# A change to a kernel

A Trainium2 kernel in raw Bass. Each change is traced through the code before it is run; then its result is given, and at the end why.

## The inputs

The reference program's inputs, by name, type and shape:

~~~text
x: float32 [6250, 256]
src: int32 [200000]
dst: int32 [200000]
edge_weight: float32 [200000]
L0_gnn_W1: float32 [256, 64]
L0_gnn_b1: float32 [64]
L0_gnn_W2: float32 [64, 32]
L0_gnn_b2: float32 [32]
L0_gnn_Wd1: float32 [32, 64]
L0_gnn_bd1: float32 [64]
L0_gnn_Wd2: float32 [64, 256]
L0_gnn_bd2: float32 [256]
L0_ffn_Wr: float32 [256, 8]
L0_ffn_W1s: float32 [256, 1024]
L0_ffn_b1s: float32 [1024]
L0_ffn_W2s: float32 [1024, 256]
L0_ffn_b2s: float32 [256]
L0_ffn_W1p: float32 [8, 256, 1024]
L0_ffn_b1p: float32 [8, 1024]
L0_ffn_W2p: float32 [8, 1024, 256]
L0_ffn_b2p: float32 [8, 256]
~~~

## The kernel

This version passes the check below. Parts that the changes do not touch are left out, as marked.

~~~python
import concourse.bass as bass
from concourse import mybir
from contextlib import ExitStack
def gnn_moe_kernel(nc, x, src, dst, ew, gw1, gb1, gw2, gb2, wd1, bd1, wd2, bd2,
                   wr, w1s, b1s, w2s, b2s, w1p, b1p, w2p, b2p, out):
    f32, i32, u32, f32r = mybir.dt.float32, mybir.dt.int32, mybir.dt.uint32, mybir.dt.float32r
    ALU, ACT, AX = mybir.AluOpType, mybir.ActivationFunctionType, mybir.AxisListType
    P = 128
    N, D = x.shape
    E = src.shape[0]
    H, L = gw2.shape
    NE = wr.shape[1]
    F = w1s.shape[1]
    KD, KF = D // P, F // P
    NB = -(-N // P)
    NP = NB * P
    LASTB = N - (NB - 1) * P
    UC, UD = 8, 16
    UA = 5
    P2 = P // 2
    NH = NP // P2
    NTILE = -(-E // (P * 2 * UD)) * 2 * UD
    RB = -(-NTILE // P)
# ... lines 24 to 30 left out
    EPS = 1e-5
    g1_dram = nc.dram_tensor("g1_table", (NP, H), f32).ap()
    g2_dram = nc.dram_tensor("g2_table", (NP, L), f32).ap()
    span_dram = nc.dram_tensor("span_scratch", (2, RB * P // UC), i32).ap()
    UT = 2 * P
# ... lines 36 to 38 left out
    with ExitStack() as ctx:
        graph = ExitStack()
        def sb(name, shape, dt=f32):
            return ctx.enter_context(nc.sbuf_tensor(name, shape, dt))
        def sbg(name, shape, dt=f32):
# ... lines 44 to 49 stand in the diff
        tri = sb("tri", [P, P])
        ones = sb("ones", [P, P])
        ident = sb("ident", [P, P])
        valid = sb("valid", [P, 1])
        mv = sb("mv", [P, NB, 2])
        rstd = sb("rstd", [P, NB])
# ... lines 56 to 62 left out
        xT = normal.enter_context(nc.sbuf_tensor("xT", [P, KD, NP], f32))
# ... lines 64 to 66 left out
        acc = sbg("acc", [P, NB * H])
        def acc_of(C):
            return acc[:, 0:NB * C].rearrange("p (b c) -> p b c", c=C)
        dis = sbg("dis", [P, NB])
        stat = sbg("stat", [P, NB, 6])
        tmp = sbg("tmp", [P, NB])
        half = sbg("half", [P, NB])
# ... lines 74 to 84 stand in the diff
        with ExitStack() as c1:
            rows = [c1.enter_context(nc.sbuf_tensor(f"rows{k}", [P, RB, P], f32)) for k in range(3)]
            irow = c1.enter_context(nc.sbuf_tensor("irow", [P, RB, P], i32))
            mm = c1.enter_context(nc.sbuf_tensor("mm", [P, 2, RB], f32))
            mmg = c1.enter_context(nc.sbuf_tensor("mmg", [RB, 2, P // UC], f32))
            mmi = c1.enter_context(nc.sbuf_tensor("mmi", [RB, 2, P // UC], i32))
            q4 = c1.enter_context(nc.sbuf_tensor("q4", [1, 2, RB * P // UC], i32))
            q4f = c1.enter_context(nc.sbuf_tensor("q4f", [1, 2, NG], f32))
            nvf = c1.enter_context(nc.sbuf_tensor("nvf", [1, 2, NG], f32))
            dsti = c1.enter_context(nc.sbuf_tensor("dsti", [P, NTILE], i32))
# ... lines 95 to 100 stand in the diff
            block = c1.enter_context(nc.Block())
            RBF = FULL // P
            RR = FULL - RBF * P
            xb = x[0:(NB - 1) * P, :].rearrange("(b p) d -> p b d", p=P)
            @block.sync
            def _(sp):
# ... lines 107 to 110 left out
                sp.wait_ge(s_pad, 1)
                load(irow, dst, s_dst)
                sp.wait_ge(s_pad, 2)
# ... lines 114 to 130 stand in the diff
                pool.memset(ones[:, :], 1.0)
                pool.memset(half[:, :], -0.5)
                pool.memset(zer[:, :], 0.0)
# ... lines 134 to 138 left out
                pool.affine_select(out=tri[:, :], in_=tri[:, :], compare_op=ALU.is_gt, fill=0.0,
                                   base=0, pattern=[[1, P]], channel_multiplier=-1)
                pool.affine_select(out=valid[:, :], in_=valid[:, :], compare_op=ALU.is_ge, fill=0.0,
# ... lines 142 to 147 stand in the diff
                def link(ins):
# ... lines 149 to 157 stand in the diff
                v.tensor_reduce(mm[:, 0, :], rows[1][:, :, :], AX.X, ALU.min)
                v.tensor_reduce(mm[:, 1, :], rows[1][:, :, :], AX.X, ALU.max).then_inc(s_mm, 1)
                v.wait_ge(s_ew, 48)
                v.wait_ge(s_src, 48)
                v.tensor_copy(rows[0][:, :, :], irow[:, :, :]).then_inc(s_conv, 1)
# ... lines 163 to 168 left out
                for b0 in range(0, RB, 4):
                    for a in range(3):
                        k += 1
# ... lines 172 to 177 stand in the diff
                before, more = nvf[:, 0, :], nvf[:, 1, :]
                first, last = q4f[:, 0, :], q4f[:, 1, :]
                link(v.tensor_copy(spans[:, 0, :], first))
                link(v.tensor_scalar(spans[:, 1, :], last, 1.0, None, ALU.add))
# ... lines 182 to 185 left out
                link(v.tensor_scalar(spans[:, 2, :], before, float(NB), None, ALU.add))
                d = edges[:, 1, 0:NTILE]
                link(v.tensor_copy(dsti[:, :], d))
                link(v.tensor_scalar(dsti[:, :], dsti[:, :], P2.bit_length() - 1, None, ALU.arith_shift_right))
# ... lines 190 to 205 stand in the diff
                pe.wait_ge(s_mm, 1)
                pe.transpose(bank[0][0:RB, 0:P], mm[:, 0, :], ident[:, :])
                pe.transpose(bank[0][0:RB, P:2 * P], mm[:, 1, :], ident[:, :]).then_inc(s_mmt, 1)
# ... lines 209 to 218 left out
        def edge_pass(name, C, table):
            U = UC
            groups = NG
            with ExitStack() as c:
# ... lines 223 to 233 left out
                def _(act):
                    with nc.scalar.Fori(0, groups // 4) as i:
                        for n in range(4):
                            g = i * 4 + n
                            act.wait_ge(s_pe, g + 1)
                            act.activation(idx[:, n, :], edges[:, 0, bass.ds(g * U, U)], ACT.Copy).then_inc(s_idx, 1)
                            act.wait_ge(s_vec, g + 1)
                            act.activation(cols[:, n % 2, :, :], edges[:, 1:3, bass.ds(g * U, U)], ACT.Copy).then_inc(s_cols, 1)
                @block.gpsimd
                def _(pool):
                    with nc.gpsimd.Fori(0, groups // 4) as i:
                        for n in range(4):
                            pool.wait_ge(s_idx, i * 4 + n + 1)
                            pool.sem_inc(s_mark, 1)
                            for j in range(U):
                                pool.indirect_dma_start(out=msg[:, n, j, :], out_offset=None, in_=table,
                                                        in_offset=bass.IndirectOffsetOnAxis(ap=idx[:, n, j:j + 1], axis=0)).then_inc(s_g[n], 16)
# ... lines 251 to 284 left out
                def _(pe):
# ... lines 286 to 292 left out
                    pe.sem_inc(s_mm[1], 1)
                    pe.sem_inc(s_mm[2], NB + 1)
                    def add(a, n, k):
# ... lines 296 to 299 left out
                    with nc.tensor.Fori(0, groups // 4) as i:
                        for n in range(4):
# ... lines 302 to 304 left out
                            pe.sem_inc(s_mark, 1)
                            pe.wait_ge(s_oh[s], turn + 1)
                            add(first, n, s)
                            with nc.tensor.If(end > first + 1):
                                shift = extra(pe, g)
                                with nc.tensor.Fori(first + 1, end) as a:
                                    pe.wait_ge(s_oh[2], shift + a)
                                    add(a, n, 2)
                                pe.wait_ge(s_mm[2], shift + end)
# ... lines 314 to 373 stand in the diff
                ohl = c.enter_context(nc.sbuf_tensor("onehot_low", [P, 2, UD, P2], f32))
# ... lines 375 to 382 stand in the diff
                    return cols.unsqueeze(2).broadcast_to([P, u, n])
                @block.vector
                def _(v):
                    with nc.vector.Fori(0, NB) as i:
                        for s in range(2):
                            g = i * 2 + s
                            v.wait_ge(s_u, g + 1)
                            v.tensor_tensor(ohl[:, s, :, :], iota[:, 0:P2].unsqueeze(1).broadcast_to([P, UD, P2]),
                                            spread(dst_low[:, bass.ds(g * UD, UD)], UD, P2), ALU.is_equal).then_inc(s_b, 1)
                            v.tensor_tensor(ohh[:, s, 0:UV, :], iota[:, 0:NH].unsqueeze(1).broadcast_to([P, UV, NH]),
                                            spread(dst_high[:, bass.ds(g * UD, UV)], UV, NH), ALU.is_equal).then_inc(s_p, 1)
                @block.gpsimd
                def _(pool):
                    with nc.gpsimd.Fori(0, NB) as i:
# ... lines 397 to 403 stand in the diff
                def _(act):
                    def copy_h(t):
                        act.wait_ge(s_h, t + 1)
                        act.activation(acc[:, bass.ds(t * H, H)], bank[1][:, 0:H], ACT.Copy).then_inc(s_a, 1)
                    def highs(i, s):
                        g = i * 2 + s
                        act.wait_ge(s_u, g + 1)
                        for j in range(UA):
                            last = act.activation(sq[:, s, j, :], iota[:, 0:NH], ACT.Square, bias=dst_neg[:, bass.ds(g * UD + UV + j, 1)])
                        last.then_inc(s_sq, 1)
                        act.wait_ge(s_sq, g + 1)
                        act.activation(ohh[:, s, UV:UD, :], sq[:, s, :, :], ACT.Relu, bias=ones[:, 0:1], scale=-1.0).then_inc(s_pa, 1)
                    act.sem_inc(s_x, 1)
                    act.sem_inc(s_a, 1)
                    def normalise_row(t):
                        act.activation(xn[:, 0, :], xr[:, bass.ds(t, 1), :].rearrange("p a d -> p (a d)"), ACT.Identity,
                                       bias=nmr[:, bass.ds(t, 1)], scale=rstd[:, bass.ds(t, 1)]).then_inc(s_n, 1)
                    def copy_xt(t):
                        act.wait_ge(s_t, t + 1)
                        act.activation(xt[:, :, :], bank[0][:, 0:KD * P].rearrange("p (k c) -> p k c", k=KD), ACT.Copy).then_inc(s_x, 1)
# ... lines 424 to 431 left out
                    highs(NB - 1, 1)
                    copy_xt(NB - 1)
# ... lines 434 to 440 stand in the diff
                        pe.wait_ge(s_p, g + 1)
                        pe.wait_ge(s_pa, g + 1)
                        pe.wait_ge(s_wt1, g + 1)
                        for j in range(UD):
                            last = pe.matmul(bank[7][0:P2, 0:NH], wol[:, s, j, :], ohh[:, s, j, :], start=False, stop=True, skip_group_check=True)
                        last.then_inc(s_u, 1)
                    with nc.tensor.Fori(0, NB) as i:
                        degrees(i, 0)
                        pe.wait_ge(s_n, i + 1)
                        pe.wait_ge(s_x, i + 1)
                        for k in range(KD):
                            last = pe.transpose(bank[0][:, k * P:(k + 1) * P], xn[:, 0, k * P:(k + 1) * P], ident[:, :])
                        last.then_inc(s_t, 1)
                        degrees(i, 1)
# ... lines 455 to 461 stand in the diff
                s_s, s_c = sem("degrees_copied"), sem("degrees_by_block")
                low_high = c.enter_context(nc.sbuf_tensor("degrees", [P2, NH], f32))
                shift = c.enter_context(nc.sbuf_tensor("shift", [P2, P], f32))
                block = c.enter_context(nc.Block())
                @block.tensor
                def _(pe):
                    pe.wait_ge(s_s, 1)
                    for h, place in enumerate((ident[0:P2, :], shift[:, :])):
                        last = pe.matmul(bank[6][:, 0:NB], place, low_high[:, :].rearrange("r (b h) -> r h b", h=2)[:, h, :], start=(h == 0), stop=(h == 1))
                    last.then_inc(s_c, 1)
                @block.vector
                def _(v):
                    v.memset(shift[:, 0:P2], 0.0)
                    v.tensor_copy(shift[:, P2:P], ident[0:P2, 0:P2])
                    v.tensor_copy(low_high[:, :], bank[7][0:P2, 0:NH]).then_inc(s_s, 1)
                    v.wait_ge(s_c, 1)
                    v.tensor_scalar(tmp[:, :], bank[6][:, 0:NB], 1e-12, None, ALU.max).then_inc(s_m, 1)
                    v.tensor_scalar(dis[:, :], bank[6][:, 0:NB], 0.0, None, ALU.is_gt).then_inc(s_v, 1)
                    v.wait_ge(s_p, 1)
                    v.wait_ge(s_v, 1)
                    v.tensor_tensor(dis[:, :], dis[:, :], mv[:, :, 1], ALU.mult).then_inc(s_v, 1)
                    v.wait_ge(s_v, 2)
                    v.tensor_tensor(acc_of(H), acc_of(H), dis[:, :].unsqueeze(2).broadcast_to([P, NB, H]), ALU.mult).then_inc(s_v, 1)
                @block.gpsimd
                def _(pool):
                    pool.wait_ge(s_m, 1)
                    pow_neg_half(pool, mv[:, :, 1], tmp[:, :]).then_inc(s_p, 1)
                @block.sync
                def _(sp):
                    sp.wait_ge(s_v, 3)
                    sp.dma_start(g1_dram.rearrange("(b p) c -> p b c", p=P), acc_of(H)).then_inc(s_d, 16)
                    sp.wait_ge(s_d, 16)
            edge_pass("c1", H, g1_dram)
            hT = xT[:, 0, :]
            def finish_conv(name, C, brow):
                with ExitStack() as c:
                    s_c, s_t, s_e = sem(f"relu_{name}"), sem(f"hT_psum_{name}"), sem(f"hT_{name}")
                    block = c.enter_context(nc.Block())
                    @block.vector
                    def _(v):
                        a = acc_of(C)
                        v.tensor_tensor(a, sums[:, 0:NB * C].rearrange("p (b c) -> p b c", c=C), dis[:, :].unsqueeze(2).broadcast_to([P, NB, C]), ALU.mult).then_inc(s_c, 1)
                        v.wait_ge(s_c, 1)
                        v.tensor_tensor(a, a, brow[:, :].unsqueeze(1).broadcast_to([P, NB, C]), ALU.add).then_inc(s_c, 1)
                        v.wait_ge(s_c, 2)
                        v.tensor_scalar(a, a, 0.0, None, ALU.max).then_inc(s_c, 1)
                    @block.tensor
                    def _(pe):
                        pe.wait_ge(s_c, 3)
                        for q, t0 in enumerate(range(0, NB, 4)):
                            if q >= 2:
                                pe.wait_ge(s_e, q - 1)
                            for t in range(t0, min(t0 + 4, NB)):
                                last = pe.transpose(bank[q % 2][0:C, (t - t0) * P:(t - t0 + 1) * P], acc[:, t * C:(t + 1) * C], ident[:, :])
                            last.then_inc(s_t, 1)
                    @block.scalar
                    def _(act):
                        for q, t0 in enumerate(range(0, NB, 4)):
# ... lines 520 to 527 stand in the diff
                s_d, s_dr, s_y, s_sg, s_x1, s_bn, s_ag, s_var = (sem(w) for w in (
                    "d_psum", "d_relu", "xhat_psum", "sigmoid", "x1", "stats2", "aggregated2", "variance2"))
                s_one, s_pw, s_n, s_t, s_e, s_wr = (sem(w) for w in ("ones_row", "rstd2", "normed2", "transposed2", "xT_ready", "wr_in"))
                sg = c.enter_context(nc.sbuf_tensor("sg", [P, 2, D], f32))
# ... lines 532 to 540 left out
                def _(sp):
                    sp.dma_start(wrt[:, :, :], wr.rearrange("(k p) e -> p k e", p=P)).then_inc(s_wr, 16)
                    load_raw(sp, w1s, w2s, s_raw)
# ... lines 544 to 618 left out
                def _(pool):
                    for g in range(NT):
                        pool.wait_ge(s_var, g + 1)
                        r = slice(g * TS, (g + 1) * TS)
                        pool.tensor_tensor(rstd[:, r], tmp[:, r], half[:, r], ALU.pow).then_inc(s_pw, 1)
        graph.close()
        UPPER, REST_ = 0, 1
# ... lines 626 to 628 left out
        with ExitStack() as c:
# ... lines 630 to 649 left out
            s_w, s_i, s_ch, s_dl, s_wt = sem("ffn_biases_in"), sem("expert_ids"), sem("routerchain"), sem("gap"), sem("topw_set")
            block = c.enter_context(nc.Block())
            @block.sync
            def _(sp):
                sp.dma_start(b1r[0:NE * KF, :], b1p.rearrange("e (k p) -> (e k) p", p=P)).then_inc(s_w, 16)
                sp.dma_start(b1r[NE * KF:(NE + 1) * KF, :], b1s.rearrange("(k p) -> k p", p=P)).then_inc(s_w, 16)
            @block.gpsimd
            def _(pool):
                pool.memset(zer[:, :], 0.0)
                pool.iota(ei[:, :], pattern=[[1, NE]], base=0, channel_multiplier=0).then_inc(s_i, 1)
            @block.tensor
            def _(pe):
                pe.wait_ge(s_w, 32)
                pe.transpose(bank[1][:, 0:(NE + 1) * KF], b1r[:, :], ident[0:(NE + 1) * KF, 0:(NE + 1) * KF]).then_inc(s_bt, 1)
                pe.wait_ge(s_both, 1)
                pe.matmul(bank[2][:, 0:NB * NE], tri[:, :], both[:, :, :].rearrange("p b e -> p (b e)"), start=True, stop=True)
                pe.matmul(bank[3][:, 0:NB * NE], ones[:, :], both[:, :, :].rearrange("p b e -> p (b e)"), start=True, stop=True).then_inc(s_cnt, 1)
            @block.scalar
            def _(act):
                act.wait_ge(s_raw, 32)
                act.activation(w1[:, UPPER, :, :], raw1[:, :, :], ACT.Copy).then_inc(s_split_u, 1)
                act.activation(w2[:, UPPER, :, :], raw2[:, :, :], ACT.Copy).then_inc(s_split_u, 1)
                act.wait_ge(s_dl, 1)
                act.activation(topw[:, :, :], dl[:, :, :], ACT.Sigmoid).then_inc(s_wt, 1)
# ... lines 674 to 676 left out
                def link(ins):
                    n[0] += 1
                    ins.then_inc(s_ch, 1)
                    v.wait_ge(s_ch, n[0])
# ... lines 681 to 722 left out
        class Unit:
# ... lines 724 to 752 left out
            def gelu(self, act, u, e, W=UT):
                for q in range(4):
                    act.wait_ge(self.s_h, u * 4 + q + 1)
# ... lines 756 to 760 left out
                    act.activation(self.h[:, UPPER, q * KQ:(q + 1) * KQ, 0:W], self.g[:, q * KQ:(q + 1) * KQ, 0:W], ACT.Copy).then_inc(self.s_hu, 1)
            def rests(self, v, u, W=UT):
                for q in range(4):
                    v.wait_ge(self.s_hu, u * 4 + q + 1)
                    f = slice(q * KQ, (q + 1) * KQ)
                    v.tensor_tensor(self.h[:, REST_, f, 0:W], self.g[:, f, 0:W], self.h[:, UPPER, f, 0:W].bitcast(f32), ALU.subtract).then_inc(self.s_hr, 1)
        with normal, shared, ExitStack() as c:
            TG1 = 2
            STEPS1 = (NB - 1) // TG1
            assert NB - 1 == TG1 * STEPS1
            b2s_t = c.enter_context(nc.sbuf_tensor("b2s_sb", [P, D], f32))
# ... lines 772 to 778 stand in the diff
            @block.sync
            def _(sp):
                load_raw(sp, w1p[0], w2p[0], s_raw)
                sp.dma_start(b2s_t[:, :], b2s.rearrange("(o d) -> o d", o=1).broadcast_to([P, D])).then_inc(s_b2, 16)
                sp.wait_ge(s_zs, 1)
                for e in range(NE):
                    end = sp.value_load(ends[0:1, e:e + 1], min_val=1, max_val=UMAX)
                    sp.dma_start(x_dram[bass.ds((end - 1) * UT, UT), :].rearrange("(h p) d -> p h d", p=P), zeros[:, :, :]).then_inc(s_z, 16)
                sp.dma_start(x_dram[bass.ds(end * UT, UT), :].rearrange("(h p) d -> p h d", p=P), zeros[:, :, :]).then_inc(s_z, 16)
                with nc.sync.Fori(end, UMAX + 1) as u:
                    sp.dma_start(y_dram[bass.ds(u * UT, UT), :].rearrange("(h p) d -> p h d", p=P), zeros[:, :, :]).then_inc(s_zy, 16)
                sp.wait_ge(s_z, 16 * (NE + 1))
                with nc.sync.Fori(0, end) as u:
                    sp.sem_inc(s_zy, 16)
                sp.wait_ge(s_zy, (UMAX + 1) * 16)
            @block.tensor
            def _(pe):
                pe.sem_inc(sh.s_yd, 1)
                with nc.tensor.Fori(0, STEPS1) as i:
                    sh.up(pe, i, w1)
                    sh.down(pe, i, w2)
                sh.up(pe, STEPS1, w1, P)
                sh.down(pe, STEPS1, w2, P)
            @block.scalar
            def _(act):
                with nc.scalar.Fori(0, STEPS1) as i:
                    sh.gelu(act, i, NE)
                sh.gelu(act, STEPS1, NE, P)
            @block.vector
            def _(v):
                v.memset(zeros[:, :, :], 0.0).then_inc(s_zs, 1)
                def split_x(u, t, W=UT):
# ... lines 811 to 818 stand in the diff
                        v.wait_ge(s_sc[j], i * 32)
                    v.tensor_copy(idx[:, j, :], slots[:, bass.ds(t, 1), :].rearrange("p a k -> p (a k)"))
                    v.tensor_scalar(xn4[:, j, :], xr[:, bass.ds(t, 1), :].rearrange("p a d -> p (a d)"),
                                    mv[:, bass.ds(t, 1), 0:1].rearrange("p a b -> p (a b)"),
                                    rstd[:, bass.ds(t, 1)], ALU.subtract, ALU.mult).then_inc(s_n, 1)
                def add(u, t, W=UT):
# ... lines 825 to 827 left out
                    last.then_inc(s_b, 1)
                    v.wait_ge(s_b, u + 1)
                    v.wait_ge(sh.s_y, u + 1)
# ... lines 831 to 833 left out
                    last.then_inc(sh.s_yd, 1)
# ... lines 835 to 837 left out
                v.wait_ge(s_b2, 16)
# ... lines 839 to 845 left out
                sh.rests(v, STEPS1 - 1)
                split_x(STEPS1, NB - 1, P)
                add(STEPS1 - 1, NB - 3)
                sh.rests(v, STEPS1, P)
# ... lines 850 to 860 stand in the diff
                with nc.gpsimd.Fori(0, STEPS1) as i:
                    for j in range(TG1):
                        scatter(i * TG1 + j, j, P)
                scatter(NB - 1, 0, LASTB)
                for j in range(TG1):
                    pool.wait_ge(s_sc[j], 32 * (STEPS1 + (j == 0)))
        with ExitStack() as c:
            w1 = c.enter_context(nc.sbuf_tensor("w1_parts", [P, 2, 2, KD, F], f32r))
            w2 = c.enter_context(nc.sbuf_tensor("w2_parts", [P, 2, 2, KF, D], f32r))
            b2t = c.enter_context(nc.sbuf_tensor("b2_sb", [P, 2, D], f32))
            xin = c.enter_context(nc.sbuf_tensor("xin", [P, 2, D], f32))
# ... lines 872 to 879 stand in the diff
                return eng.value_load(ends[0:1, e:e + 1], min_val=1, max_val=UMAX)
            def unit(table, u):
                return table[bass.ds(u * UT, UT), :].rearrange("(h p) d -> p h d", p=P)
            @block.gpsimd
            def _(pool):
                def bias(e):
                    pool.dma_start(b2t[:, e % 2, :], b2p[e].rearrange("(o d) -> o d", o=1).broadcast_to([P, D])).then_inc(s_b2[e % 2], 16)
                bias(0)
                pool.wait_ge(s_w[0], 2)
                for e in range(1, NE):
# ... lines 890 to 896 stand in the diff
                        pool.tensor_copy(w[:, e % 2, UPPER, :, :], raw[:, :, :]).then_inc(s_pu, 1)
                        pool.wait_ge(s_pu, 4 * (e - 1) + 2 * k + 1)
                        pool.tensor_tensor(w[:, e % 2, REST_, :, :], raw[:, :, :], w[:, e % 2, UPPER, :, :].bitcast(f32), ALU.subtract).then_inc(s_pu, 1)
                    pool.wait_ge(s_pu, 4 * e)
                    pool.sem_inc(s_w[e % 2], 2)
            @block.sync
            def _(sp):
                sp.dma_start(xin[:, :, :], unit(x_dram, 0)).then_inc(s_xin, 16)
                total = expert_end(sp, NE - 1)
                with nc.sync.Fori(0, total) as u:
                    sp.wait_ge(s_t, u + 1)
                    sp.dma_start(xin[:, :, :], unit(x_dram, u + 1)).then_inc(s_xin, 16)
# ... lines 909 to 915 stand in the diff
                def transposes(n):
                    pe.wait_ge(s_xin, n * 16 + 16)
                    for h in range(2):
                        for k in range(KD):
                            last = pe.transpose(bank[4][:, k * UT + h * P:k * UT + (h + 1) * P], xin[:, h, k * P:(k + 1) * P], ident[:, :])
                    last.then_inc(s_t, 1)
                transposes(0)
                first = 0
                for e in range(NE):
                    s = e % 2
                    end = expert_end(pe, e)
                    pe.wait_ge(s_w[s], 2 * (e // 2 + 1))
# ... lines 928 to 933 left out
            def _(act):
                act.wait_ge(s_raw, 64)
                act.activation(w1[:, 0, UPPER, :, :], raw1[:, :, :], ACT.Copy).then_inc(s_split_u, 1)
                act.activation(w2[:, 0, UPPER, :, :], raw2[:, :, :], ACT.Copy).then_inc(s_split_u, 1)
                first = 0
                for e in range(NE):
                    end = expert_end(act, e)
                    with nc.scalar.Fori(first, end) as u:
                        un.gelu(act, u, e)
                    first = end
            @block.vector
            def _(v):
                v.sem_inc(s_st, 16)
                def take(n):
                    v.wait_ge(s_t, n + 1)
                    rows = bank[4][:, 0:KD * UT].rearrange("p (k c) -> p k c", k=KD)
# ... lines 950 to 954 left out
                v.tensor_tensor(w1[:, 0, REST_, :, :], raw1[:, :, :], w1[:, 0, UPPER, :, :].bitcast(f32), ALU.subtract).then_inc(s_w[0], 1)
                v.tensor_tensor(w2[:, 0, REST_, :, :], raw2[:, :, :], w2[:, 0, UPPER, :, :].bitcast(f32), ALU.subtract).then_inc(s_w[0], 1)
                first = 0
                for e in range(NE):
                    end = expert_end(v, e)
                    v.wait_ge(s_b2[e % 2], 16 * (e // 2 + 1))
                    with nc.vector.Fori(first, end) as u:
                        un.rests(v, u)
                        take(u + 1)
                        v.wait_ge(s_st, u * 16 + 16)
# ... lines 965 to 969 left out
        with ExitStack() as c:
            TG = 8
            STEPS = (NB - 1) // TG
# ... lines 973 to 986 stand in the diff
                with nc.gpsimd.Fori(0, STEPS) as i:
                    for j in range(TG):
                        gather(i * TG + j, j, P)
                gather(NB - 1, 0, LASTB)
            @block.vector
            def _(v):
                def request(t, j):
                    v.tensor_copy(idx[:, j, :], slots[:, bass.ds(t, 1), :].rearrange("p a k -> p (a k)")).then_inc(s_ix, 1)
                def combine(i, j, t, rows=P):
                    v.wait_ge(s_g[j], i * 32 + 32)
                    o = xr[0:rows, bass.ds(t, 1), :].rearrange("p a d -> p (a d)")
                    for k in range(2):
                        w = topw[0:rows, bass.ds(t, 1), k:k + 1].rearrange("p a b -> p (a b)")
                        v.scalar_tensor_tensor(out=o, in0=got[0:rows, j, k, :], scalar=w, in1=o, op0=ALU.mult, op1=ALU.add).then_inc(s_cm, 1)
                        v.wait_ge(s_cm, t * 2 + k + 1)
# ... lines 1002 to 1013 left out
            def _(sp):
                with nc.sync.Fori(0, STEPS) as i:
                    sp.wait_ge(s_cm, i * (2 * TG) + 2 * TG)
                    sp.dma_start(out[bass.ds(i * (TG * P), TG * P), :].rearrange("(b p) d -> p b d", p=P),
                                 xr[:, bass.ds(i * TG, TG), :]).then_inc(s_sv, 16)
                sp.wait_ge(s_cm, 2 * NB)
                sp.dma_start(out[(NB - 1) * P:N, :], xr[0:LASTB, NB - 1, :]).then_inc(s_sv, 16)
                sp.wait_ge(s_sv, 16 * (STEPS + 1))
# ... lines 1022 to 1040 left out
~~~

## The check

Each version is built for the chip and then run in the instruction-level simulator with its race detector on. The run must end, and the outputs must be finite and agree with the reference within bounds. A version can fail by a data race, a semaphore race, a deadlock, NaN or inf, wrong values, a read of memory that it has not written, or a refusal by the build. The simulator fills memory that was never written with NaN and refuses most reads of bytes that still belong to an earlier tile.

## Change 1, to the kernel above

~~~diff
--- before.py
+++ after.py
@@ -44,6 +44,7 @@
             return graph.enter_context(nc.sbuf_tensor(name, shape, dt))
         def sem(name):
             return ctx.enter_context(nc.semaphore(name))
+        s_mark = sem("marks")
         sums = ctx.enter_context(nc.psum_tensor("psum", [P, 8 * 512], f32))
         bank = [sums[:, i * 512:(i + 1) * 512] for i in range(8)]
         xr = sb("xr", [P, NB, D])
@@ -74,11 +75,17 @@
         spans = sbg("spans", [1, 3, NG], i32)
         nmr = sbg("nmr", [P, NB])
         xn = sbg("xn", [P, 2, D])
+        gw1_t = sbg("gw1_sb", [P, KD, H])
+        gw2_t = sbg("gw2_sb", [H, 1, L])
+        b1row = sbg("gb1_sb", [P, H])
+        b2row = sbg("gb2_sb", [P, L])
+        wd1t = sbg("wd1_sb", [L, H])
+        wd2t = sbg("wd2_sb", [H + 1, D])
+        bd1c = sbg("bd1_sb", [H, 1])
         dst_low, dst_high, dst_neg = (xT[:, 0, k * NTILE:(k + 1) * NTILE] for k in range(3))
         def load_raw(eng, a, b, s):
             eng.dma_start(raw1[:, :, :], a.rearrange("(k p) f -> p k f", p=P)).then_inc(s, 16)
             eng.dma_start(raw2[:, :, :], b.rearrange("(k p) d -> p k d", p=P)).then_inc(s, 16)
-        s_mark = sem("marks")
         s_raw, s_split_u, s_split = sem("raw_in"), sem("weights_upper"), sem("weights_split")
         def pow_neg_half(pool, out_, in_):
             return nc.gpsimd.tensor_tensor(out_, in_, half[:, :], ALU.pow)
@@ -95,6 +102,7 @@
             iotai = c1.enter_context(nc.sbuf_tensor("iotai", [P, P + NB], i32))
             zer = c1.enter_context(nc.sbuf_tensor("zer", [1, NG], f32))
             s_pad, s_src, s_dst, s_ew = sem("pad_set"), sem("src_in"), sem("dst_in"), sem("ew_in")
+            s_xb, s_w, s_var, s_r = sem("x_rest_in"), sem("gnn_weights_in"), sem("variance"), sem("rstd1")
             s_x, s_xpad, s_conv, s_id = sem("x_in"), sem("xpad_set"), sem("rows_ready"), sem("consts_set")
             s_tp, s_ev, s_mm, s_mmt = sem("edges_transposed"), sem("edges_copied"), sem("minmax_ready"), sem("minmax_transposed")
             s_blk, s_sd, s_sl, s_ch, s_ch2, s_srcc = sem("blocks_ready"), sem("span_stored"), sem("span_loaded"), sem("vchain"), sem("pchain"), sem("src_used")
@@ -114,17 +122,28 @@
                 load(rows[2], ew, s_ew)
                 sp.wait_ge(s_srcc, 1)
                 load(irow, src, s_src)
-                sp.wait_ge(s_xpad, 1)
-                for q in range(4):
-                    a, b = q * (NB - 1) // 4, (q + 1) * (NB - 1) // 4
-                    sp.dma_start(xr[:, a:b, :], xb[:, a:b, :]).then_inc(s_x, 16)
-                sp.dma_start(xr[0:LASTB, NB - 1, :], x[(NB - 1) * P:N, :]).then_inc(s_x, 16)
                 sp.wait_ge(s_blk, 1)
                 for m in range(2):
                     sp.dma_start(span_dram[m, :].rearrange("(b k) -> b k", b=RB), mmi[:, m, :]).then_inc(s_sd, 16)
                 sp.wait_ge(s_sd, 32)
                 sp.dma_start(q4[:, :, :], span_dram.rearrange("(o m) g -> o m g", o=1)).then_inc(s_sl, 16)
+                sp.dma_start(gw1_t[:, :, :], gw1.rearrange("(k p) h -> p k h", p=P)).then_inc(s_w, 16)
+                sp.dma_start(gw2_t[:, 0, :], gw2).then_inc(s_w, 16)
+                sp.dma_start(b1row[:, :], gb1.rearrange("(o h) -> o h", o=1).broadcast_to([P, H])).then_inc(s_w, 16)
+                sp.dma_start(b2row[:, :], gb2.rearrange("(o h) -> o h", o=1).broadcast_to([P, L])).then_inc(s_w, 16)
+                sp.dma_start(wd1t[:, :], wd1).then_inc(s_w, 16)
+                sp.dma_start(wd2t[0:H, :], wd2).then_inc(s_w, 16)
+                sp.dma_start(wd2t[H:H + 1, :], bd2.rearrange("(o h) -> o h", o=1)).then_inc(s_w, 16)
+                sp.dma_start(bd1c[:, :], bd1.rearrange("(h o) -> h o", o=1)).then_inc(s_w, 16)
                 sp.wait_ge(s_sl, 16)
+                sp.wait_ge(s_w, 128)
+            XA = (NB - 1) // 2
+            @block.scalar
+            def _(act):
+                act.wait_ge(s_xpad, 1)
+                act.dma_start(xr[:, 0:XA, :], xb[:, 0:XA, :]).then_inc(s_x, 16)
+                act.dma_start(xr[:, XA:NB - 1, :], xb[:, XA:NB - 1, :]).then_inc(s_xb, 16)
+                act.dma_start(xr[0:LASTB, NB - 1, :], x[(NB - 1) * P:N, :]).then_inc(s_xb, 16)
             @block.gpsimd
             def _(pool):
                 pool.memset(ident[:, :], 0.0)
@@ -142,6 +161,8 @@
                                    base=LASTB - 1, pattern=[[0, 1]], channel_multiplier=-1)
                 pool.affine_select(out=ident[:, :], in_=ident[:, :], compare_op=ALU.not_equal, fill=1.0,
                                    base=0, pattern=[[-1, P]], channel_multiplier=1).then_inc(s_id, 1)
+                pool.wait_ge(s_var, 1)
+                pow_neg_half(pool, rstd[:, :], tmp[:, :]).then_inc(s_r, 1)
             @block.vector
             def _(v):
                 n = [0]
@@ -149,9 +170,9 @@
                     n[0] += 1
                     ins.then_inc(s_ch, 1)
                     v.wait_ge(s_ch, n[0])
+                v.memset(xr[:, NB - 1, :], 0.0).then_inc(s_xpad, 1)
                 v.memset(irow[:, RBF, :], N - 1).then_inc(s_pad, 1)
                 v.memset(rows[2][:, RBF, :], 0.0).then_inc(s_pad, 1)
-                v.memset(xr[:, NB - 1, :], 0.0).then_inc(s_xpad, 1)
                 v.wait_ge(s_dst, 48)
                 link(v.tensor_copy(rows[1][:, :, :], irow[:, :, :]))
                 v.memset(irow[:, RBF, :], 0).then_inc(s_srcc, 1)
@@ -172,6 +193,9 @@
                         v.wait_ge(s_tp, k)
                         w = min(4, RB - b0) * P
                         v.tensor_copy(edges[:, a, b0 * P:b0 * P + w], bank[1 + (k - 1) % 4][:, 0:w]).then_inc(s_ev, 1)
+                v.wait_ge(s_x, 16)
+                for t in range(XA):
+                    v.bn_stats(stat[:, t, :], xr[:, t, :])
                 v.wait_ge(s_sl, 16)
                 link(v.tensor_copy(q4f[:, :, :], q4[:, :, 0:NG]))
                 v.wait_ge(s_id, 1)
@@ -190,16 +214,18 @@
                 link(v.tensor_copy(dst_high, dsti[:, :]))
                 v.scalar_tensor_tensor(out=dst_low, in0=dst_high, scalar=float(-P2), in1=d, op0=ALU.mult, op1=ALU.add)
                 v.tensor_scalar(dst_neg, dst_high, -1.0, None, ALU.mult)
-                v.wait_ge(s_x, 80)
-                for t in range(NB):
+                v.wait_ge(s_xb, 32)
+                for t in range(XA, NB):
                     last = v.bn_stats(stat[:, t, :], xr[:, t, :])
                 link(last)
                 for t in range(NB):
                     last = v.bn_aggr(mv[:, t, :], stat[:, t, :])
                 link(last)
-                link(v.tensor_scalar(tmp[:, :], mv[:, :, 1], EPS, None, ALU.add))
+                v.tensor_scalar(tmp[:, :], mv[:, :, 1], EPS, None, ALU.add).then_inc(s_var, 1)
                 v.tensor_copy(iota[:, :], iotai[:, 0:P])
                 v.tensor_copy(base[:, :], iotai[:, P:P + NB])
+                v.wait_ge(s_r, 1)
+                v.scalar_tensor_tensor(out=nmr[:, :], in0=mv[:, :, 0], scalar=-1.0, in1=rstd[:, :], op0=ALU.mult, op1=ALU.mult)
             @block.tensor
             def _(pe):
                 pe.wait_ge(s_id, 1)
@@ -314,60 +340,7 @@
                                 pe.sem_inc(s_mark, 1)
                             pe.wait_ge(s_mm[s], turn + 2)
                             pe.sem_inc(s_pe, 1)
-        with ExitStack() as c:
-            s_r = sem("rstd1")
-            block = c.enter_context(nc.Block())
-            @block.gpsimd
-            def _(pool):
-                pow_neg_half(pool, rstd[:, :], tmp[:, :]).then_inc(s_r, 1)
-            @block.vector
-            def _(v):
-                v.wait_ge(s_r, 1)
-                v.scalar_tensor_tensor(out=nmr[:, :], in0=mv[:, :, 0], scalar=-1.0, in1=rstd[:, :], op0=ALU.mult, op1=ALU.mult)
-        def make_table(name, K, pieces, lhsT_of, w_tile, C, table):
-            with ExitStack() as c:
-                s_h, s_s, s_d = sem(f"rows_{name}"), sem(f"scaled_{name}"), sem(f"stored_{name}")
-                block = c.enter_context(nc.Block())
-                @block.tensor
-                def _(pe):
-                    for t in range(NB):
-                        if t >= 2:
-                            pe.wait_ge(s_s, t - 1)
-                        for k in range(pieces):
-                            last = pe.matmul(bank[t % 2][:, 0:C], lhsT_of(k, t), w_tile[0:K, k, :], start=(k == 0), stop=(k == pieces - 1))
-                        last.then_inc(s_h, 1)
-                @block.vector
-                def _(v):
-                    for t in range(NB):
-                        v.wait_ge(s_h, t + 1)
-                        v.tensor_scalar(acc[:, t * C:(t + 1) * C], bank[t % 2][:, 0:C], dis[:, t:t + 1], None, ALU.mult).then_inc(s_s, 1)
-                @block.sync
-                def _(sp):
-                    sp.wait_ge(s_s, NB)
-                    sp.dma_start(table.rearrange("(b p) c -> p b c", p=P), acc_of(C)).then_inc(s_d, 16)
-                    sp.wait_ge(s_d, 16)
-        with ExitStack() as cg:
-            w1t = cg.enter_context(nc.sbuf_tensor("gw1_sb", [P, KD, H], f32))
-            w2t = cg.enter_context(nc.sbuf_tensor("gw2_sb", [H, 1, L], f32))
-            b1row = cg.enter_context(nc.sbuf_tensor("gb1_sb", [P, H], f32))
-            b2row = cg.enter_context(nc.sbuf_tensor("gb2_sb", [P, L], f32))
-            wd1t = cg.enter_context(nc.sbuf_tensor("wd1_sb", [L, H], f32))
-            wd2t = cg.enter_context(nc.sbuf_tensor("wd2_sb", [H + 1, D], f32))
-            bd1c = cg.enter_context(nc.sbuf_tensor("bd1_sb", [H, 1], f32))
-            with ExitStack() as c:
-                s_w = sem("gnn_weights_in")
-                block = c.enter_context(nc.Block())
-                @block.sync
-                def _(sp):
-                    sp.dma_start(w1t[:, :, :], gw1.rearrange("(k p) h -> p k h", p=P)).then_inc(s_w, 16)
-                    sp.dma_start(w2t[:, 0, :], gw2).then_inc(s_w, 16)
-                    sp.dma_start(b1row[:, :], gb1.rearrange("(o h) -> o h", o=1).broadcast_to([P, H])).then_inc(s_w, 16)
-                    sp.dma_start(b2row[:, :], gb2.rearrange("(o h) -> o h", o=1).broadcast_to([P, L])).then_inc(s_w, 16)
-                    sp.dma_start(wd1t[:, :], wd1).then_inc(s_w, 16)
-                    sp.dma_start(wd2t[0:H, :], wd2).then_inc(s_w, 16)
-                    sp.dma_start(wd2t[H:H + 1, :], bd2.rearrange("(o h) -> o h", o=1)).then_inc(s_w, 16)
-                    sp.dma_start(bd1c[:, :], bd1.rearrange("(h o) -> h o", o=1)).then_inc(s_w, 16)
-                    sp.wait_ge(s_w, 128)
+        if True:
             with ExitStack() as c:
                 UV = UD - UA
                 ohh = c.enter_context(nc.sbuf_tensor("onehot_high", [P, 2, UD, NH], f32))
@@ -375,8 +348,8 @@
                 wol = c.enter_context(nc.sbuf_tensor("weighted_low", [P, 2, UD, P2], f32))
                 sq = c.enter_context(nc.sbuf_tensor("square", [P, 2, UA, NH], f32))
                 xt = c.enter_context(nc.sbuf_tensor("xt", [P, KD, P], f32))
-                s_p, s_b, s_wt1, s_sq, s_pa, s_u, s_go = (sem(w) for w in (
-                    "high_onehots", "low_onehots", "weighted", "squares", "high_onehots_act", "degrees_added", "weigh_started"))
+                s_p, s_b, s_wt1, s_sq, s_pa, s_u = (sem(w) for w in (
+                    "high_onehots", "low_onehots", "weighted", "squares", "high_onehots_act", "degrees_added"))
                 s_n, s_t, s_x, s_h, s_a = (sem(w) for w in ("row_normed", "row_transposed", "xt_ready", "h1_psum", "h1_copied"))
                 block = c.enter_context(nc.Block())
                 def spread(cols, u, n):
@@ -397,7 +370,7 @@
                         for s in range(2):
                             g = i * 2 + s
                             pool.wait_ge(s_b, g + 1)
-                            pool.sem_inc(s_go, 1)
+                            pool.sem_inc(s_mark, 1)
                             pool.tensor_tensor(wol[:, s, :, :], ohl[:, s, :, :], spread(edges[:, 2, bass.ds(g * UD, UD)], UD, P2),
                                                ALU.mult).then_inc(s_wt1, 1)
                 @block.scalar
@@ -434,7 +407,7 @@
                     copy_h(NB - 1)
                 @block.tensor
                 def _(pe):
-                    pe.matmul(bank[7][0:P2, 0:NH], ident[:, 0:P2], ones[:, 0:NH], start=True, stop=True).then_inc(s_go, 1)
+                    pe.matmul(bank[7][0:P2, 0:NH], ident[:, 0:P2], ones[:, 0:NH], start=True, stop=True).then_inc(s_mark, 1)
                     pe.sem_inc(s_u, 2)
                     def degrees(i, s):
                         g = i * 2 + s
@@ -455,7 +428,7 @@
                         pe.wait_ge(s_x, i + 2)
                         pe.wait_ge(s_a, i + 1)
                         for k in range(KD):
-                            last = pe.matmul(bank[1][:, 0:H], xt[:, k, :], w1t[:, k, :], start=(k == 0), stop=(k == KD - 1))
+                            last = pe.matmul(bank[1][:, 0:H], xt[:, k, :], gw1_t[:, k, :], start=(k == 0), stop=(k == KD - 1))
                         last.then_inc(s_h, 1)
             with ExitStack() as c:
                 s_v, s_m, s_p, s_d = sem("dis_step"), sem("degree_ready"), sem("degree_root"), sem("table1_stored")
@@ -520,8 +493,62 @@
                             w = min(4, NB - t0) * P
                             act.wait_ge(s_t, q + 1)
                             act.activation(hT[0:C, t0 * P:t0 * P + w], bank[q % 2][0:C, 0:w], ACT.Copy).then_inc(s_e, 1)
-            finish_conv("c1", H, b1row)
-            make_table("g2", H, 1, lambda k, t: hT[0:H, t * P:(t + 1) * P], w2t, L, g2_dram)
+            with ExitStack() as c:
+                s_c, s_t, s_e, s_m, s_a, s_d = sem("relu_c1"), sem("hT_psum_c1"), sem("hT_c1"), sem("rows_g2"), sem("scaled_g2"), sem("stored_g2")
+                block = c.enter_context(nc.Block())
+                chunks = [(q, t0, min(4, NB - t0)) for q, t0 in enumerate(range(0, NB, 4))]
+                assert NB * H <= 6 * 512 + P
+                spare = [bank[6][:, (k + 1) * P:(k + 2) * P] for k in range(2)]
+                def turned(q):
+                    return bank[7] if q % 2 == 0 else bank[0]
+                @block.vector
+                def _(v):
+                    def relu(q, t0, n):
+                        a = acc[:, t0 * H:(t0 + n) * H].rearrange("p (b c) -> p b c", c=H)
+                        d = dis[:, t0:t0 + n].unsqueeze(2).broadcast_to([P, n, H])
+                        v.tensor_tensor(a, sums[:, t0 * H:(t0 + n) * H].rearrange("p (b c) -> p b c", c=H), d, ALU.mult).then_inc(s_c, 1)
+                        v.wait_ge(s_c, 3 * q + 1)
+                        v.tensor_tensor(a, a, b1row[:, :].unsqueeze(1).broadcast_to([P, n, H]), ALU.add).then_inc(s_c, 1)
+                        v.wait_ge(s_c, 3 * q + 2)
+                        v.tensor_scalar(a, a, 0.0, None, ALU.max).then_inc(s_c, 1)
+                    def scale(q, t0, n):
+                        v.wait_ge(s_m, q + 1)
+                        v.tensor_tensor(acc[:, t0 * L:(t0 + n) * L].rearrange("p (b c) -> p b c", c=L),
+                                        spare[q % 2][:, 0:n * L].rearrange("p (b c) -> p b c", c=L),
+                                        dis[:, t0:t0 + n].unsqueeze(2).broadcast_to([P, n, L]), ALU.mult).then_inc(s_a, 1)
+                    for chunk in chunks:
+                        relu(*chunk)
+                        if chunk[0] >= 2:
+                            scale(*chunks[chunk[0] - 2])
+                    for chunk in chunks[-2:]:
+                        scale(*chunk)
+                @block.tensor
+                def _(pe):
+                    def product(q, t0, n):
+                        pe.wait_ge(s_e, q + 1)
+                        if q >= 2:
+                            pe.wait_ge(s_a, q - 1)
+                        for t in range(t0, t0 + n):
+                            last = pe.matmul(spare[q % 2][:, (t - t0) * L:(t - t0 + 1) * L], hT[0:H, t * P:(t + 1) * P], gw2_t[:, 0, :], start=True, stop=True)
+                        last.then_inc(s_m, 1)
+                    for q, t0, n in chunks:
+                        pe.wait_ge(s_c, 3 * q + 3)
+                        for t in range(t0, t0 + n):
+                            last = pe.transpose(turned(q)[0:H, (t - t0) * P:(t - t0 + 1) * P], acc[:, t * H:(t + 1) * H], ident[:, :])
+                        last.then_inc(s_t, 1)
+                        if q > 0:
+                            product(*chunks[q - 1])
+                    product(*chunks[-1])
+                @block.scalar
+                def _(act):
+                    for q, t0, n in chunks:
+                        act.wait_ge(s_t, q + 1)
+                        act.activation(hT[0:H, t0 * P:(t0 + n) * P], turned(q)[0:H, 0:n * P], ACT.Copy).then_inc(s_e, 1)
+                @block.sync
+                def _(sp):
+                    sp.wait_ge(s_a, len(chunks))
+                    sp.dma_start(g2_dram.rearrange("(b p) c -> p b c", p=P), acc_of(L)).then_inc(s_d, 16)
+                    sp.wait_ge(s_d, 16)
             edge_pass("c2", L, g2_dram)
             finish_conv("c2", L, b2row)
             with ExitStack() as c:
@@ -772,7 +799,7 @@
             xn4 = c.enter_context(nc.sbuf_tensor("xn4", [P, TG1, D], f32))
             idx = c.enter_context(nc.sbuf_tensor("slot_of", [P, TG1, 2], u32))
             zeros = c.enter_context(nc.sbuf_tensor("zeros", [P, 2, D], f32))
-            s_b2, s_zs, s_z, s_zy, s_n, s_go, s_b = sem("shared_bias_in"), sem("zeros_set"), sem("tails_zeroed"), sem("unused_zeroed"), sem("normed"), sem("scatter_started"), sem("bias_added")
+            s_b2, s_zs, s_z, s_zy, s_n, s_xu, s_b = sem("shared_bias_in"), sem("zeros_set"), sem("tails_zeroed"), sem("unused_zeroed"), sem("normed"), sem("rows_upper"), sem("bias_added")
             s_sc = [sem(f"scattered{j}") for j in range(TG1)]
             sh = Unit(c, "shared")
             block = c.enter_context(nc.Block())
@@ -811,8 +838,8 @@
                     if not isinstance(u, int) or u > 0:
                         v.wait_ge(sh.s_h, u * 4)
                     rows = xT[:, :, bass.ds(t * P, W)]
-                    v.tensor_copy(sh.x[:, UPPER, :, 0:W], rows).then_inc(s_go, 1)
-                    v.wait_ge(s_go, u + 1)
+                    v.tensor_copy(sh.x[:, UPPER, :, 0:W], rows).then_inc(s_xu, 1)
+                    v.wait_ge(s_xu, u + 1)
                     v.tensor_tensor(sh.x[:, REST_, :, 0:W], rows, sh.x[:, UPPER, :, 0:W].bitcast(f32), ALU.subtract).then_inc(sh.s_x, 1)
                 def prepare(i, j, t):
                     if not isinstance(i, int) or i > 0:
@@ -850,11 +877,10 @@
                 add(STEPS1, NB - 1, P)
             @block.gpsimd
             def _(pool):
-                s_p = sem("scatter_started_pool")
                 pool.wait_ge(s_z, 16 * (NE + 1))
                 def scatter(n, j, rows):
                     pool.wait_ge(s_n, n + 1)
-                    pool.sem_inc(s_p, 1)
+                    pool.sem_inc(s_mark, 1)
                     for k in range(2):
                         pool.indirect_dma_start(out=x_dram, out_offset=bass.IndirectOffsetOnAxis(ap=idx[0:rows, j, k:k + 1], axis=0),
                                                 in_=xn4[0:rows, j, :], in_offset=None).then_inc(s_sc[j], 16)
@@ -872,8 +898,8 @@
             ysb = c.enter_context(nc.sbuf_tensor("ysb", [P, 2, D], f32))
             s_w = [sem(f"expert_ready{k}") for k in range(2)]
             s_b2 = [sem(f"expert_bias{k}") for k in range(2)]
-            s_xin, s_t, s_xu, s_st, s_tok, s_praw, s_pu = (sem(w) for w in (
-                "unit_in", "unit_transposed", "unit_upper", "unit_stored", "expert_done", "raw_in_pool", "weights_upper_pool"))
+            s_xin, s_t, s_xu, s_st, s_praw, s_pu = (sem(w) for w in (
+                "unit_in", "unit_transposed", "unit_upper", "unit_stored", "raw_in_pool", "weights_upper_pool"))
             un = Unit(c, "routed")
             block = c.enter_context(nc.Block())
             def expert_end(eng, e):
@@ -890,7 +916,7 @@
                     load_raw(pool, w1p[e], w2p[e], s_praw)
                     if e >= 2:
                         pool.wait_ge(un.s_yd, expert_end(pool, e - 2) + 1)
-                        pool.sem_inc(s_tok, 1)
+                        pool.sem_inc(s_mark, 1)
                     bias(e)
                     pool.wait_ge(s_praw, 32 * e)
                     for k, (w, raw) in enumerate(((w1, raw1), (w2, raw2))):
@@ -909,7 +935,7 @@
                     sp.wait_ge(un.s_yd, u + 2)
                     sp.dma_start(unit(y_dram, u), ysb[:, :, :]).then_inc(s_st, 16)
                 sp.wait_ge(s_st, total * 16 + 16)
-                sp.sem_inc(s_tok, 1)
+                sp.sem_inc(s_mark, 1)
             @block.tensor
             def _(pe):
                 pe.sem_inc(un.s_yd, 1)
@@ -973,14 +999,14 @@
             assert NB - 1 == TG * STEPS
             got = c.enter_context(nc.sbuf_tensor("got", [P, TG, 2, D], f32))
             idx = c.enter_context(nc.sbuf_tensor("result_of", [P, TG, 2], u32))
-            s_ix, s_cm, s_go, s_sv = sem("result_slots"), sem("combined"), sem("gather_started"), sem("out_stored")
+            s_ix, s_cm, s_sv = sem("result_slots"), sem("combined"), sem("out_stored")
             s_g = [sem(f"results_in{j}") for j in range(TG)]
             block = c.enter_context(nc.Block())
             @block.gpsimd
             def _(pool):
                 def gather(n, j, rows):
                     pool.wait_ge(s_ix, n + 1)
-                    pool.sem_inc(s_go, 1)
+                    pool.sem_inc(s_mark, 1)
                     for k in range(2):
                         pool.indirect_dma_start(out=got[0:rows, j, k, :], out_offset=None, in_=y_dram,
                                                 in_offset=bass.IndirectOffsetOnAxis(ap=idx[0:rows, j, k:k + 1], axis=0)).then_inc(s_g[j], 16)
~~~

### Trace

1. Hunks in order.
- `s_mark` is created earlier.
- Seven weight tiles become `sbg` tiles.
- c1 gains `s_xb`, `s_w`, `s_var`, `s_r`.
- SP loses the x loads and gains eight weight loads. ACT takes the x loads.
- Pool computes `rstd` inside c1.
- On vector, the `xr` memset moves first, `bn_stats` splits at XA, and `nmr` moves in.
- The rstd block, `make_table` and the weight block go.
- `s_go`, `s_p` and `s_tok` become `s_mark` or `s_xu`. `w1t` becomes `gw1_t`.
- `finish_conv("c1")` plus the g2 table become one block on `sums`, `acc`, `hT`, `spare` (bank 6) and `turned` (banks 7 and 0).

2. Sizes. `assert NB - 1 == TG * STEPS` makes NB-1 a multiple of 8. The transposes into `bank[4]` span KD*UT columns, which points to D = 256 at most. NB = 49 with H = 64 gives 3136 columns, which suits the new assert limit of 3200; four L slices in a 128-column spare give L up to 32. These values are inferred and used as an example: chunks q = 0..12, the last with n = 1.

3. x loads. `v.memset(xr[:, NB - 1, :], 0.0).then_inc(s_xpad, 1)` precedes the ACT DMAs. The first DMA raises `s_x` by 16; the vector waits 16 and reads rows 0..XA-1, exactly that DMA's rows. Two DMAs raise `s_xb` to 32, and the wait is for the full 32, so partial counts cannot satisfy it. The old wait of 80 on `s_x` is gone with its five loads. ACT's DMA is an HWDGE copy without cast, which the Trainium skill's DMA page allows.

4. Could the new vector waits deadlock? `s_x` depends only on `s_xpad`, raised by the first vector instruction. SP sends its span loads after `s_blk`, whose producer is in lines left out. The new weight loads follow the `s_sl` load, and eight times 16 meets `sp.wait_ge(s_w, 128)`. No cycle appears.

5. Pool `pow`: who wrote its inputs? `tmp` comes from the vector with `s_var`. `half` comes from a pool memset ahead of the `affine_select` that raises `s_id`; the vector takes `v.wait_ge(s_id, 1)` before raising `s_var`, and pool waits for that. `rstd` is then read after `s_r`, while `mv` was linked after `bn_aggr`. The early `bn_stats` writes are covered by `link(last)` on the same in-order engine. That chain closes.

6. Weights. `gw1_t`, `gw2_t`, `b1row` and the rest are loaded inside c1 and waited for before its block ends. The degree block reads `gw1_t[:, k, :]` with the loaded shape. Growth during c1 is a couple of KiB per partition, and the full total cannot be formed from the printed lines. Whether an omitted line still names `w1t` cannot be seen.

7. `s_mark`. In the printed lines it receives increments from PE, pool and SP, and no printed line waits on it. The old `s_go`, `s_tok` and `s_p` were likewise never waited on, except the shared-unit `s_go`, which is renamed `s_xu` at both its increment and its wait. No wait is left ambiguous.

8. The g2 block, transposes. q=0 writes bank 7 after `s_c` 3. q=1 writes bank 0 after `s_c` 6. Does bank 0 still hold unread sums? Bank 0 holds columns 0..511, chunks 0 and 1, both consumed at `s_c` 6. For q=2, bank 7 is rewritten after `product(0)` waited `s_e` 1, so ACT's copy of chunk 0 is finished. A middle trip, q=6, has `product(4)` waiting `s_e` 5 in trip 5, which covers the copy of chunk 4. Relu(q) for q >= 2 reads bank 1 or above, apart from `turned`. These banks are separated.

9. `acc` reuse. `scale(0)` writes columns 0..127 after `s_m` 1, which follows ACT's copy and hence the chunk 0 transpose. `scale(k)` writes 128k..128k+127, inside chunk k//2, always transposed by then. The last scale(12) writes 1536..1567. The table store waits `s_a` 13. No overlap is unordered.

10. `spare`. Both halves lie in bank 6: columns 128..255 and 256..383. Is the same half protected? `product(2)` waits `s_a` 1, so scale(0) has finished reading `spare[0]`. By bytes this holds.

11. Is the bank protected? Take q=3. The vector runs relu(3), raising `s_c` to 12, and then scale(1), which waits `s_m` 2, already given by product(1). It reads `bank[6]` 256..383 on partitions 0..127. PE waits `s_c` 12, transposes chunk 3, and runs `product(2)` after `s_e` 3 and `pe.wait_ge(s_a, q - 1)` with value 1. That wait covers scale(0) only. Nothing orders scale(1)'s read against product(2)'s write at columns 128..255 of the same bank and quadrants. The Trainium skill's PSUM page says that a TensorE write and a VectorE read in one bank and quadrant collide even at disjoint columns, and asks for guards per bank.

12. The tail has it again. relu(12) reads sums 3072..3135, which is `bank[6]` 0..63, after scale(9). `product(10)` in PE trip 11 needs `s_c` 36 and `s_a` 9; relu(12) raises 37 and beyond. Those two are unordered too. The removed `make_table` used `bank[t % 2]`, so its two buffers sat in different banks.

13. Do the `start=True` matmuls in bank 6 spoil values? They clear written bits only, and no accumulation is open there; the vector still reads the old sums. Each block's product is a single matmul. Values stand under a byte-level view.

14. Weighing. The load split, `rstd` chain, `acc` reuse and semaphore counts close. What remains is bank 6, shared between PE writes and vector reads through `spare` and the last relu, guarded per half and not per bank. It recurs on nearly every chunk. If the check treats a bank as the unit of conflict, it is met first in the g2 block, at scale(0) against product(1). If only bytes count, nothing printed fails. The forecast leans to the conflict.

Verdict before the run: it fails with a data race (chance of passing: 45 in 100).

### Result

The version failed with a data race.

~~~text
PsumBankConflict: PSUM bank conflict (core 0): DVE READ(psum) and the earlier PE WRITE(psum) both use PSUM bank 6, partitions 0-31, and nothing orders them: the earlier instruction is PE instruction #3787 and engine DVE is only synchronized with PE instructions through #3779.
Prior Instruction I-1874 :  PE Matmult out=[dt.float32@psum_set+3424:[[4096, 128], [1, 32]]] in=[dt.float32@gw2_sb_set:[[32, 64], [1, 32]], dt.float32@xT_set+896:[[12544, 64], [1, 128]]] start_tensor_calc=True stop_tensor_calc=True tile_size=(64, 128) tile_position=(0, 0)  update:S[rows_g2]++1
Current Instruction I-1773 : DVE TensorTensor wait:S[rows_g2]>=1 out=[dt.float32@acc_set:[[3136, 128], [1, 128]]] in=[dt.float32@psum_set+3200:[[4096, 128], [1, 128]], dt.float32@dis_set:[[49, 128], [1, 4], [0, 32]]] op=AluOpType.mult  update:S[scaled_g2]++1
~~~

## Trying a fix

Step 11 found this. The waiting DVE I-1773 is scale(0), at 3200; PE I-1874, #3787, is product(1)'s last matmul, at 3424; both are in bank 6. Synchronization ends at #3779, product(0)'s last. product(q) must follow scale(q-1), and the last products must follow step 12's relu(12) read.

~~~diff
--- before.py
+++ after.py
@@ -527,6 +527,8 @@
                     def product(q, t0, n):
                         pe.wait_ge(s_e, q + 1)
-                        if q >= 2:
-                            pe.wait_ge(s_a, q - 1)
+                        if q >= 1:
+                            pe.wait_ge(s_a, q)
+                        if q + 3 >= len(chunks):
+                            pe.wait_ge(s_c, 3 * len(chunks) - 2)
                         for t in range(t0, t0 + n):
                             last = pe.matmul(spare[q % 2][:, (t - t0) * L:(t - t0 + 1) * L], hT[0:H, t * P:(t + 1) * P], gw2_t[:, 0, :], start=True, stop=True)
~~~

Each product now follows the previous scale, and each scale already waits for its own product. Products 10 to 12 also wait for `s_c` 37, relu(12)'s PSUM read, while scale(9) puts that read after product(9). The vector reaches 37 without product(10), so no cycle forms. Remaining risks are the simulator's view of sums read after `start=True` cleared their written bits, and some second fault in the load split or omitted lines. Chance of passing: 80 in 100.

The patched version passed the check.

The run confirms the patch as a whole, and it accepted the last sums read after `start=True` had cleared bits; the patched version was not run on a chip. It cures the fault. It gives up the overlap of each product with the previous scale. The `s_c` 37 wait adds order at product(10) alone, as 11 and 12 already follow 39. No run tested that wait by itself.

## Why change 1 failed

The bank and quadrant decide, not the bytes, as the Trainium skill's PSUM page has it. Before the change, `finish_conv` ended its block ahead of `make_table`, whose `s_s` wait guarded each reuse of a bank.

A chip is exposed too: by that page an overlap raises `PSUM_COLLISION` and may return wrong reads. The overlap depends on timing; not run.

The trace in hindsight. The forecast was right. Step 11 decided it by asking whether the bank, not just the half, was guarded; step 14 named the very pair of the message. One phrase of step 11 is false: "already given by product(1)". `scale(1)` waits for `s_m` 2, and nothing makes `product(1)` finish before `relu(3)` does. The finding does not need it.

Step 2's guessed sizes are settled by the message: 49 blocks, 3136 = 49 × 64, L = 32. Step 14's doubt whether the bank is the unit is settled: it is. Step 12's second fault, `relu(12)` in bank 6 against `product(10)`, holds by the code but no message names it; the patched version orders the two with the wait on `s_c`. Steps 4 and 6 rested on left-out lines.

To carry over. When a change places two PSUM buffers of a PE-to-vector pipeline in one bank, check that each matmul is ordered with every vector or scalar engine access to that bank in the 32-partition quadrants that the matmul writes, not only with those to its own columns. Look also for other data that still lies in that bank, such as sums not yet read.
